# Filling the constant rows of the stacked q and k operands in a hand-synchronised macaron layer

A Trainium2 kernel in raw Bass, reviewed for correctness before it was run.

## The reference

~~~python
import numpy as np
import jax
import jax.numpy as jnp
def _softmax(x, axis=-1):
    return jax.nn.softmax(x, axis=axis)
def _gelu(x):
    return jax.nn.gelu(x, approximate=True)
def _silu(x):
    return jax.nn.silu(x)
def _sigmoid(x):
    return jax.nn.sigmoid(x)
def _layernorm(x, axis=-1, eps=1e-05):
    m = jnp.mean(x, axis=axis, keepdims=True)
    v = jnp.var(x, axis=axis, keepdims=True)
    return (x - m) / jnp.sqrt(v + eps)
def _scatter_add(tgt, idx, src, axis=0):
    return tgt.at[idx].add(src)
def _segment_sum(src, seg, n):
    return jax.ops.segment_sum(src, seg, n)
kernel_name = 'mk_macaron_d1_jaxref_r8_245403'
def setup_inputs(seed: int=0):
    np.random.seed(seed)
    _w = jnp.asarray
    def _L0_attn_setup():
        import jax, jax.numpy as jnp
        import numpy as np
        HIDDEN = 128
        N_HEADS = 16
        D_HEAD = HIDDEN // N_HEADS
        def _rope(q, k):
            B, H, N, d = q.shape
            inv_freq = 1.0 / 10000.0 ** (jnp.arange(0, d, 2, dtype=jnp.float32) / d)
            pos = jnp.arange(N, dtype=jnp.float32)
            thetas = pos[:, None] * inv_freq[None, :]
            cos, sin = (jnp.cos(thetas), jnp.sin(thetas))
            def rot(x):
                xp = x.reshape(B, H, N, d // 2, 2)
                xx, xy = (xp[..., 0], xp[..., 1])
                rx = xx * cos - xy * sin
                ry = xx * sin + xy * cos
                return jnp.stack([rx, ry], axis=-1).reshape(B, H, N, d)
            return (rot(q), rot(k))
        key = jax.random.key(seed)
        ks = jax.random.split(key, 9)
        B, N, Hd = (4, 256, HIDDEN)
        s = 1.0 / np.sqrt(Hd)
        return {'x': jax.random.normal(ks[0], (B, N, Hd), jnp.float32), 'Wq': jax.random.normal(ks[1], (Hd, Hd), jnp.float32) * s, 'bq': jax.random.normal(ks[2], (Hd,), jnp.float32) * 0.02, 'Wk': jax.random.normal(ks[3], (Hd, Hd), jnp.float32) * s, 'bk': jax.random.normal(ks[4], (Hd,), jnp.float32) * 0.02, 'Wv': jax.random.normal(ks[5], (Hd, Hd), jnp.float32) * s, 'bv': jax.random.normal(ks[6], (Hd,), jnp.float32) * 0.02, 'Wo': jax.random.normal(ks[7], (Hd, Hd), jnp.float32) * s, 'bo': jax.random.normal(ks[8], (Hd,), jnp.float32) * 0.02}
    _L0_attn_in = _L0_attn_setup()
    def _L0_ffn_setup():
        import jax, jax.numpy as jnp
        import numpy as np
        EPS = 1e-05
        def _quantize(W):
            gamma = jnp.mean(jnp.abs(W))
            return jnp.clip(jnp.round(W / (gamma + EPS)), -1.0, 1.0)
        key = jax.random.key(seed)
        k_x, k_w1, k_b1, k_w2, k_b2 = jax.random.split(key, 5)
        n_embd = 128
        d_ff = 4 * n_embd
        B, S = (4, 512)
        bound1 = 1.0 / np.sqrt(n_embd)
        bound2 = 1.0 / np.sqrt(d_ff)
        x = jax.random.normal(k_x, (B, S, n_embd), dtype=jnp.float32)
        W1 = jax.random.uniform(k_w1, (d_ff, n_embd), jnp.float32, -bound1, bound1)
        b1 = jax.random.uniform(k_b1, (d_ff,), jnp.float32, -bound1, bound1)
        W2 = jax.random.uniform(k_w2, (n_embd, d_ff), jnp.float32, -bound2, bound2)
        b2 = jax.random.uniform(k_b2, (n_embd,), jnp.float32, -bound2, bound2)
        return {'x': x, 'W1': W1, 'b1': b1, 'W2': W2, 'b2': b2}
    _L0_ffn_in = _L0_ffn_setup()
    _d = {'L0_attn_x': _L0_attn_in['x'], 'L0_attn_Wq': _L0_attn_in['Wq'], 'L0_attn_bq': _L0_attn_in['bq'], 'L0_attn_Wk': _L0_attn_in['Wk'], 'L0_attn_bk': _L0_attn_in['bk'], 'L0_attn_Wv': _L0_attn_in['Wv'], 'L0_attn_bv': _L0_attn_in['bv'], 'L0_attn_Wo': _L0_attn_in['Wo'], 'L0_attn_bo': _L0_attn_in['bo'], 'L0_ffn_W1': _L0_ffn_in['W1'], 'L0_ffn_b1': _L0_ffn_in['b1'], 'L0_ffn_W2': _L0_ffn_in['W2'], 'L0_ffn_b2': _L0_ffn_in['b2']}
    _x0 = _d['L0_attn_x']
    _d['L0_attn_x'] = jax.random.normal(jax.random.fold_in(jax.random.key(seed), 1), (8, 512, 128), dtype=_x0.dtype)
    del _x0
    return _d
def reference(L0_attn_x, L0_attn_Wq, L0_attn_bq, L0_attn_Wk, L0_attn_bk, L0_attn_Wv, L0_attn_bv, L0_attn_Wo, L0_attn_bo, L0_ffn_W1, L0_ffn_b1, L0_ffn_W2, L0_ffn_b2):
    def _L0_attn_ref(x, Wq, bq, Wk, bk, Wv, bv, Wo, bo):
        import jax, jax.numpy as jnp
        import numpy as np
        HIDDEN = 128
        N_HEADS = 16
        D_HEAD = HIDDEN // N_HEADS
        def _rope(q, k):
            B, H, N, d = q.shape
            inv_freq = 1.0 / 10000.0 ** (jnp.arange(0, d, 2, dtype=jnp.float32) / d)
            pos = jnp.arange(N, dtype=jnp.float32)
            thetas = pos[:, None] * inv_freq[None, :]
            cos, sin = (jnp.cos(thetas), jnp.sin(thetas))
            def rot(x):
                xp = x.reshape(B, H, N, d // 2, 2)
                xx, xy = (xp[..., 0], xp[..., 1])
                rx = xx * cos - xy * sin
                ry = xx * sin + xy * cos
                return jnp.stack([rx, ry], axis=-1).reshape(B, H, N, d)
            return (rot(q), rot(k))
        B, N, _ = x.shape
        H, d = (N_HEADS, D_HEAD)
        q = (x @ Wq.T + bq).reshape(B, N, H, d).transpose(0, 2, 1, 3)
        k = (x @ Wk.T + bk).reshape(B, N, H, d).transpose(0, 2, 1, 3)
        v = (x @ Wv.T + bv).reshape(B, N, H, d).transpose(0, 2, 1, 3)
        q, k = _rope(q, k)
        scores = jnp.einsum('bhnd,bhmd->bhnm', q, k) / jnp.sqrt(jnp.asarray(d, x.dtype))
        attn = jax.nn.softmax(scores, axis=-1)
        out = jnp.einsum('bhnm,bhmd->bhnd', attn, v)
        out = out.transpose(0, 2, 1, 3).reshape(B, N, H * d)
        return out @ Wo.T + bo
    def _L0_ffn_ref(x, W1, b1, W2, b2):
        import jax, jax.numpy as jnp
        import numpy as np
        EPS = 1e-05
        def _quantize(W):
            gamma = jnp.mean(jnp.abs(W))
            return jnp.clip(jnp.round(W / (gamma + EPS)), -1.0, 1.0)
        Wq1 = _quantize(W1)
        Wq2 = _quantize(W2)
        h = jax.nn.relu(jnp.einsum('bsd,fd->bsf', x, Wq1) + b1)
        out = jnp.einsum('bsf,df->bsd', h, Wq2) + b2
        return out
    x = L0_attn_x
    x = x + 0.5 * _L0_ffn_ref(_layernorm(x, axis=-1), L0_ffn_W1, L0_ffn_b1, L0_ffn_W2, L0_ffn_b2)
    x = x + _L0_attn_ref(_layernorm(x, axis=-1), L0_attn_Wq, L0_attn_bq, L0_attn_Wk, L0_attn_bk, L0_attn_Wv, L0_attn_bv, L0_attn_Wo, L0_attn_bo)
    x = x + 0.5 * _L0_ffn_ref(_layernorm(x, axis=-1), L0_ffn_W1, L0_ffn_b1, L0_ffn_W2, L0_ffn_b2)
    return x
_drawn_inputs = setup_inputs
def setup_inputs(seed=0):
    import zlib
    import numpy as np
    out = dict(_drawn_inputs(seed))
    spreads = {}
    factors = {'L0_attn_Wq': 8.0,
     'L0_attn_bq': 8.0,
     'L0_attn_Wk': 8.0,
     'L0_attn_bk': 8.0,
     'L0_attn_Wv': 7.37,
     'L0_attn_bv': 33.914,
     'L0_attn_Wo': 8.0,
     'L0_attn_bo': 200.0,
     'L0_ffn_b1': 8.0,
     'L0_ffn_b2': 59.625}
    for name, (base, spread) in spreads.items():
        noise = np.random.default_rng([zlib.crc32(name.encode()), seed]).standard_normal(out[name].shape)
        drawn = base * np.exp(spread * noise) if base else spread * noise
        out[name] = jnp.asarray(drawn.astype(out[name].dtype))
    for name, factor in factors.items():
        out[name] = (out[name] * factor).astype(out[name].dtype)
    return out
~~~

## The kernel before

This version failed with a data race:

~~~text
RaceCondition: Serialization hazard (Pool instruction with Q7 core 2 writing SBUF partitions 32-47 then Pool instruction with Q7 core 0 writing SBUF partitions 32-47): the earlier instruction is Pool instruction #12 and engine Pool is only synchronized with Pool instructions through #7 when the current instruction issues; two Q7 cores both reading, or both writing, the same 16 SBUF partitions at the same time can corrupt data and hang the Pool engine (seen on trn2 hardware). Make the Pool engine wait for the earlier instruction's completion before it issues the current one.
Earlier instruction:
I-6020 :  PL TensorTensor wait:S[x0_landed]>=16 out=[dt.float32@xb_ffn1_set:[[512, 128], [1, 512]]] in=[dt.float32@resid_set:[[4096, 128], [1, 512]], dt.float32@b2_half_set:[[128, 128], [0, 4], [1, 128]]] op=AluOpType.add  update:S[xb_ffn1_ready]++1
Current instruction:
I-6021 :  PL Memset out=[dt.float32@k_stack_set+262144:[[8192, 3], [1, 8192]]] mode=Const constant=3212836864  update:S[stack_rows_filled]++1
~~~

~~~python
from contextlib import ExitStack
import numpy as np
import concourse.bass as bass
from concourse import mybir
ALU = mybir.AluOpType
ACT = mybir.ActivationFunctionType
AX_X = mybir.AxisListType.X
F32 = mybir.dt.float32
F32R = mybir.dt.float32r
F16 = mybir.dt.float16
BF16 = mybir.dt.bfloat16
P = 128
B, S, D = 8, 512, 128
H = 16
DH = D // H
F = 512
T = S // P
FT = F // P
QUAD = 4
NQ = H // QUAD
NPAIR = H // 2
PARTS = 2
PROD = PARTS * PARTS * DH
ROWS_MAX = PROD + 1
ROWS_EXP = ROWS_MAX + PARTS
STEPS = NPAIR * T
QSTEPS = 2 * T
ALL_STEPS = B * STEPS
ALL_QUADS = B * NQ
LEAD = 12
PV_LAG = 3
RING = 4
UNITS = 3
WIN = 48
ODD = 16
LN_EPS = 1e-5
Q_EPS = 1e-5
SCALE = float(DH) ** -0.5
STACK_LANDED = 16 * 8
ROPE_STEPS = 5
SPLIT_STEPS = 2
CONST_DMAS = 10
AHEAD = {"ffn1": 2, "proj": 1, "post": -1, "core": 0}
SIDE = {
    0: ("attn_T", 0, "proj"), 1: ("k", 0, "proj"), 2: ("q", 0, "proj"),
    3: ("heads_T", 1, "post"), 4: ("v", 0, "proj"), 5: ("max_T", 1, "core"),
    6: ("out_T", 0, "post"), 7: ("ffn1_T", 0, "ffn1"), 8: ("out", 0, "post"),
    9: ("ffn1_up", 0, "ffn1"), 10: ("ffn1_up", 1, "ffn1"), 11: ("ffn1_up", 2, "ffn1"), 12: ("ffn1_up", 3, "ffn1"),
    13: ("max_T", 2, "core"),
    14: ("ffn1_down", 0, "ffn1"), 15: ("ffn1_down", 1, "ffn1"), 16: ("ffn1_down", 2, "ffn1"), 17: ("ffn1_down", 3, "ffn1"),
    18: ("ffn2_T", 0, "post"), 19: ("heads_T", 0, "core"),
    20: ("ffn2_up", 0, "post"), 21: ("max_T", 3, "core"),
    22: ("ffn2_up", 1, "post"), 23: ("ffn2_up", 2, "post"), 24: ("ffn2_up", 3, "post"),
    25: ("ffn2_down", 0, "post"), 26: ("ffn2_down", 1, "post"), 27: ("ffn2_down", 2, "post"), 28: ("ffn2_down", 3, "post"),
    29: ("max_T", 4, "core"),
}
STATS = {0: ("ffn1", "ffn1"), 9: ("ffn2", "post"), 18: ("attn", "ffn1")}
def on(kind, b):
    return {"ffn1": b + 2 < B, "proj": b + 1 < B, "post": b > 0, "core": b < B}[kind]
def side_of(b, n):
    name, arg, kind = SIDE.get(n, (None, None, None))
    if name is None or not on(kind, b):
        return None
    if name == "max_T":
        quad = b * NQ + arg
        return (name, 0, quad, 0) if quad < ALL_QUADS else None
    return (name, arg, b + AHEAD[kind], 0)
def heads_copied_at(b, n):
    if n == 2 and b > 0:
        return b * 2 - 1
    if n == 18 and b < B:
        return b * 2
    return None
def ffn_uses(n, j, banks):
    return ([(f"{n}_T", 0, j, banks[0])] + [(f"{n}_up", f, j, banks[(1 + f) % 3]) for f in range(FT)]
            + [(f"{n}_down", t, j, banks[(1 + FT) % 3]) for t in range(T)])
PROLOGUE = (ffn_uses("ffn1", 0, (0, 1, 2)) + [("attn_T", 0, 0, 0), ("k", 0, 0, 1), ("q", 0, 0, 2), ("v", 0, 0, 0)]
            + ffn_uses("ffn1", 1, (1, 2, 0)))
EPILOGUE = ([("heads_T", 1, B - 1, 0), ("out_T", 0, B - 1, 1), ("out", 0, B - 1, 2)]
            + ffn_uses("ffn2", B - 1, (0, 1, 2)))
FILL = {("ffn1_T", 0, 0): 4, ("ffn1_up", 0, 0): 8, ("attn_T", 0, 0): 20, ("k", 0, 0): 6, ("v", 0, 0): 6,
        ("ffn1_up", 0, 1): 6, ("ffn1_down", 0, 1): 4}
FILL_FIRST = 20
FILL_BEFORE_MAX = 24
FILL_BETWEEN_MAX = 2
FILL_BEFORE_EXP = 16
TAIL_FILL = {("out_T", 0): 6, ("out", 0): 6, ("ffn2_T", 0): 30, ("ffn2_up", 0): 10, ("ffn2_down", 0): 6}
def max_use(k):
    return k if k < LEAD else LEAD + 2 * (k - LEAD) + 1
def exp_use(n):
    return LEAD + (2 * n if n < ALL_STEPS - LEAD else n + ALL_STEPS - LEAD)
def user_of(use):
    if use < LEAD:
        return "max", use
    n, half = divmod(use - LEAD, 2)
    if n < ALL_STEPS - LEAD:
        return ("max", n + LEAD) if half else ("exp", n)
    return "exp", use - LEAD - (ALL_STEPS - LEAD)
def wait(engine, semaphore, value):
    if value > 0:
        engine.wait_ge(semaphore, value)
def macaron_layer(nc, x, wq, bq, wk, bk, wv, bv, wo, bo, w1, b1, w2, b2, ident, rope_cos, rope_sin, out):
    with ExitStack() as ctx:
        def sb(name, shape, dt=F32):
            return ctx.enter_context(nc.sbuf_tensor(name, shape, dt))
        def psum(name, shape, dt=F32):
            return ctx.enter_context(nc.psum_tensor(name, shape, dt))
        def sem(name):
            return ctx.enter_context(nc.semaphore(name))
        resid = sb("resid", [P, B * T, D])
        probs = sb("probs", [P, RING, QUAD, S])
        q_stack = sb("q_stack", [P, 2, NPAIR, S], F32R)
        k_stack = sb("k_stack", [P, 2, NPAIR, S], F32R)
        v_heads = sb("v_heads", [P, 2, T * NPAIR, WIN])
        hidden = sb("hidden", [P, FT, S])
        w1_raw = sb("w1_raw", [P, F])
        w2_raw = sb("w2_raw", [P, FT, D])
        w1_q = sb("w1_q", [P, F], F16)
        w2_q = sb("w2_q", [P, FT, D])
        w_proj = sb("w_proj", [P, 4, D])
        b1_col = sb("b1_col", [P, FT])
        bqk_col = sb("bqk_col", [P, 2])
        rows = sb("rows", [P, 3, D])
        b2_half = sb("b2_half", [P, 1, D])
        bv_rows = sb("bv_rows", [P, T, D])
        ident_f = sb("ident_f", [P, P])
        ones_f = sb("ones_f", [P, P])
        cos_t = sb("cos_t", [P, S])
        sin_t = sb("sin_t", [P, S])
        abs_sum = sb("abs_sum", [P, 2])
        thr = sb("thr", [P, 3, 2])
        minus_half = sb("minus_half", [P, T])
        normed = {n: sb(f"normed_{n}", [P, T, D]) for n in ("ffn1", "attn", "ffn2")}
        stats = {n: sb(f"stats_{n}", [P, T, 6]) for n in normed}
        mean_var = {n: sb(f"mean_var_{n}", [P, T, 2]) for n in normed}
        var_eps = {n: sb(f"var_eps_{n}", [P, T]) for n in normed}
        rstd = {n: sb(f"rstd_{n}", [P, T]) for n in normed}
        xb = {n: sb(f"xb_{n}", [P, T, D]) for n in ("ffn1", "out", "ffn2")}
        is_low, is_high = (xb[n][:].rearrange("p t d -> p (t d)") for n in ("out", "ffn2"))
        x_hi = sb("x_hi", [P, S], F16)
        x_lo = sb("x_lo", [P, S], F16)
        x_T = sb("x_T", [P, S])
        qk = {n: sb(f"{n}_32", [P, S]) for n in "qk"}
        qk_swap = {n: sb(f"{n}_swap", [P, S]) for n in "qk"}
        qk_parts = {n: sb(f"{n}_parts", [P, PARTS, S], F32R) for n in "qk"}
        rope_a = {n: sb(f"rope_a_{n}", [P, S]) for n in "qk"}
        rope_b = {n: sb(f"rope_b_{n}", [P, S]) for n in "qk"}
        maxima = sb("maxima", [P, 2, 2, QSTEPS])
        max_parts = sb("max_parts", [P, 2, PARTS, QSTEPS], F32R)
        max_T = sb("max_T", [2 * PARTS * QSTEPS, P])
        heads = sb("heads", [P, S])
        sums_inv = sb("sums_inv", [P, T, NPAIR])
        attn_out = sb("attn_out", [P, T, 2, NPAIR * DH])
        attn_T = sb("attn_T", [P, S])
        unit = psum("unit", [P, UNITS, 2, S])
        heads_acc = psum("heads_acc", [P, S])
        side = psum("side", [P, S])
        scratch = {n: nc.dram_tensor(f"{n}_scratch", [2, PARTS, 2, DH, NPAIR, S], F32, kind="Internal").ap() for n in "qk"}
        s_x0 = sem("x0_landed")
        s_x = sem("x_landed")
        s_ident = sem("ident_landed")
        s_w1 = sem("w1_landed")
        s_w2 = sem("w2_landed")
        s_b1 = sem("b1_landed")
        s_const = sem("consts_landed")
        s_minus_half = sem("minus_half_set")
        s_ones = sem("ones_set")
        s_rows_fill = sem("stack_rows_filled")
        s_v_fill = sem("v_heads_filled_with_constants")
        s_bv = sem("bv_rows_ready")
        s_b2 = sem("b2_landed")
        s_b2h = sem("b2_half_ready")
        s_abs = sem("abs_sum_ready")
        s_gamma = sem("gamma_in_psum")
        s_thr = sem("thresholds_done")
        s_wq = sem("weights_quantised")
        s_stats = {n: sem(f"stats_done_{n}") for n in normed}
        s_var = {n: sem(f"var_ready_{n}") for n in normed}
        s_vareps = {n: sem(f"var_eps_ready_{n}") for n in normed}
        s_rstd = {n: sem(f"rstd_ready_{n}") for n in normed}
        s_normed = {n: sem(f"normed_{n}_ready") for n in normed}
        s_xb = {n: sem(f"xb_{n}_ready") for n in xb}
        s_T = {n: sem(f"normed_T_{n}_in_psum") for n in normed}
        s_hi = {n: sem(f"x_hi_{n}_ready") for n in ("ffn1", "ffn2")}
        s_lo = {n: sem(f"x_lo_{n}_ready") for n in ("ffn1", "ffn2")}
        s_up = {n: sem(f"up_{n}_in_psum") for n in ("ffn1", "ffn2")}
        s_hid = {n: sem(f"hidden_{n}_ready") for n in ("ffn1", "ffn2")}
        s_down = {n: sem(f"down_{n}_in_psum") for n in ("ffn1", "ffn2")}
        s_x1 = sem("x1_ready")
        s_x2 = sem("x2_ready")
        s_y = sem("y_ready")
        s_xT = sem("x_T_ready")
        s_qk_psum = {n: sem(f"{n}_in_psum") for n in "qk"}
        s_qk = {n: sem(f"{n}_32_ready") for n in "qk"}
        s_swap = {n: sem(f"{n}_swap_landed") for n in "qk"}
        s_rope = {n: sem(f"{n}_rope_steps") for n in "qk"}
        s_scratch = {n: sem(f"{n}_scratch_landed") for n in "qk"}
        s_stack = sem("stack_landed")
        s_v_psum = sem("v_in_psum")
        s_v = sem("v_heads_filled")
        s_scores = sem("scores_in_psum")
        s_max = sem("maxima_done")
        s_split = sem("max_split_steps")
        s_maxT_psum = sem("max_T_in_psum")
        s_maxT = sem("max_T_ready")
        s_maxrow = sem("max_rows_landed")
        s_scoresT = sem("scores_T_in_psum")
        s_exp = sem("probs_ready")
        s_pv = sem("heads_acc_steps")
        s_heads = sem("heads_ready")
        s_headsT = sem("heads_T_in_psum")
        s_inv = sem("sums_inv_ready")
        s_attn = sem("attn_out_ready")
        s_outT_psum = sem("attn_T_in_psum")
        s_outT = sem("attn_T_ready")
        s_out_psum = sem("out_in_psum")
        s_stored = sem("y_stored")
        def bank_of(b):
            return side[:] if b == 0 else unit[:, UNITS - 1, b - 1, :]
        def tokens_of(b):
            return bank_of(b).rearrange("p (t d) -> p t d", t=T)
        def unit_of(use):
            return unit[:, use % UNITS, :, :]
        def unit_free(use):
            if use < UNITS:
                return None
            what, n = user_of(use - UNITS)
            return (s_max if what == "max" else s_exp), n + 1
        def bank_taken(name, arg, index, _):
            if name == "max_T":
                return s_maxT, index + 1
            if name == "heads_T":
                return s_attn, index * 2 + arg + 1
            if name in ("q", "k"):
                return s_qk[name], index + 1
            if name in ("ffn1_up", "ffn2_up"):
                return s_hid[name[:4]], index * FT + (arg + 1)
            if name in ("ffn1_T", "ffn2_T"):
                return s_lo[name[:4]], index + 1
            return {"attn_T": s_xT, "v": s_v, "out_T": s_outT, "out": s_x2,
                    "ffn1_down": s_x1, "ffn2_down": s_y}[name], index + 1
        def stacked(j, g):
            return (j + 1 + (j > 0 or g > 0)) * STACK_LANDED if j >= 0 else 0
        block = ctx.enter_context(nc.Block())
        def batch_rows(j):
            return resid[:, j * T:(j + 1) * T, :]
        def rotate_begin(engine, n, j):
            done = j * ROPE_STEPS
            engine.wait_ge(s_qk[n], j + 1)
            wait(engine, s_rope[n], done)
            engine.tensor_tensor(rope_a[n][:], qk[n][:], cos_t[:], ALU.mult).then_inc(s_rope[n], 1)
        def rotate_end(engine, n, j):
            done = j * ROPE_STEPS
            engine.wait_ge(s_swap[n], (j + 1) * 32)
            engine.tensor_tensor(rope_b[n][:], qk_swap[n][:], sin_t[:], ALU.mult).then_inc(s_rope[n], 1)
            engine.wait_ge(s_rope[n], done + 2)
            engine.tensor_tensor(rope_a[n][:], rope_a[n][:], rope_b[n][:], ALU.add).then_inc(s_rope[n], 1)
            engine.wait_ge(s_rope[n], done + 3)
            wait(engine, s_scratch[n], j * 16 * PARTS)
            engine.tensor_scalar(qk_parts[n][:, 0, :], rope_a[n][:], 1.0, 0.0, ALU.mult, ALU.add).then_inc(s_rope[n], 1)
            engine.wait_ge(s_rope[n], done + 4)
            engine.tensor_tensor(qk_parts[n][:, 1, :], rope_a[n][:], qk_parts[n][:, 0, :].bitcast(F32),
                                 ALU.subtract).then_inc(s_rope[n], 1)
        @block.sync
        def _(sp):
            sp.dma_start(resid[:, 0:T, :], x[0].rearrange("(p t) d -> p t d", t=T)).then_inc(s_x0, 16)
            sp.dma_start(ident_f[:], ident).then_inc(s_ident, 16)
            sp.dma_start(b1_col[:], b1).then_inc(s_b1, 16)
            sp.dma_start(rows[:, 2, :], b2.partition_broadcast(P)).then_inc(s_b2, 16)
            for n, w in enumerate((wq, wk, wv, wo)):
                sp.dma_start(w_proj[:, n, :], w).then_inc(s_const, 16)
            for n, bias in enumerate((bq, bk)):
                sp.dma_start(bqk_col[:, n:n + 1], bias).then_inc(s_const, 16)
            sp.dma_start(cos_t[:], rope_cos).then_inc(s_const, 16)
            sp.dma_start(sin_t[:], rope_sin).then_inc(s_const, 16)
            for n, bias in enumerate((bv, bo)):
                sp.dma_start(rows[:, n, :], bias.partition_broadcast(P)).then_inc(s_const, 16)
            for j in range(1, B):
                sp.dma_start(resid[:, j * T:(j + 1) * T, :], x[j].rearrange("(p t) d -> p t d", t=T)).then_inc(s_x, 16)
            def swap(n, j):
                sp.wait_ge(s_qk[n], j + 1)
                sp.dma_start(qk_swap[n][0:P:2, :], qk[n][1:P:2, :]).then_inc(s_swap[n], 16)
                sp.dma_start(qk_swap[n][1:P:2, :], qk[n][0:P:2, :]).then_inc(s_swap[n], 16)
            def to_scratch(n, j):
                wait(sp, s_stack, stacked(j - 2, NQ - 1))
                for c in range(PARTS):
                    sp.wait_ge(s_rope[n], j * ROPE_STEPS + ROPE_STEPS - PARTS + c + 1)
                    sp.dma_start(scratch[n][j % 2, c].rearrange("e d h t -> h (e d) t"),
                                 qk_parts[n][:, c, :].bitcast(F32)).then_inc(s_scratch[n], 16)
            def stack(j, hs):
                for n in "qk":
                    sp.wait_ge(s_scratch[n], (j + 1) * 16 * PARTS)
                wait(sp, s_scoresT, (j - 1) * STEPS)
                for e in range(2):
                    for c in range(PARTS):
                        rows_c = slice(64 * e + PARTS * DH * c, 64 * e + PARTS * DH * (c + 1))
                        part = scratch["q"][j % 2, c, e, :, hs, :].rearrange("d h t -> d (h t)")
                        part = bass.AP(part.tensor, part.offset, [[0, PARTS]] + [list(y) for y in part.ap])
                        sp.dma_start(q_stack[rows_c, j % 2, hs, :].bitcast(F32).rearrange("p h t -> p (h t)"),
                                     part).then_inc(s_stack, 16)
                        parts = scratch["k"][j % 2, :, e, :, hs, :].rearrange("c d h t -> c d (h t)")
                        sp.dma_start(k_stack[rows_c, j % 2, hs, :].bitcast(F32).rearrange("p h t -> p (h t)"),
                                     parts).then_inc(s_stack, 16)
            def max_row(quad):
                g = quad % NQ
                sp.wait_ge(s_maxT, quad + 1)
                for e in range(2):
                    sp.dma_start(q_stack[64 * e + ROWS_MAX:64 * e + ROWS_EXP, quad // NQ % 2, g * 2:(g + 1) * 2, :].bitcast(F32),
                                 max_T[e * PARTS * QSTEPS:(e + 1) * PARTS * QSTEPS, :]).then_inc(s_maxrow, 16)
            sp.wait_ge(s_rows_fill, 4)
            swap("k", 0)
            swap("q", 0)
            to_scratch("k", 0)
            to_scratch("q", 0)
            stack(0, slice(0, 2))
            stack(0, slice(2, NPAIR))
            max_row(0)
            for b in range(B + 1):
                if on("proj", b):
                    swap("k", b + 1)
                    swap("q", b + 1)
                if b < B:
                    max_row(b * NQ + 1)
                if on("proj", b):
                    to_scratch("k", b + 1)
                    to_scratch("q", b + 1)
                if b < B:
                    max_row(b * NQ + 2)
                if on("proj", b):
                    stack(b + 1, slice(0, NPAIR))
                if b < B:
                    max_row(b * NQ + 3)
                if on("proj", b):
                    max_row((b + 1) * NQ)
                if b > 0:
                    sp.wait_ge(s_y, b)
                    sp.dma_start(out[b - 1].rearrange("(p t) d -> p t d", t=T), batch_rows(b - 1)).then_inc(s_stored, 16)
            sp.wait_ge(s_stored, 16 * B)
        @block.tensor
        def _(pe):
            def scores_of(k):
                if k >= ALL_STEPS:
                    return
                quad, r = divmod(k, QSTEPS)
                pair = (quad % NQ) * 2 + r // T
                t = r % T
                if r == 0:
                    pe.wait_ge(s_stack, stacked(*divmod(quad, NQ)))
                if (free := unit_free(max_use(k))) is not None:
                    pe.wait_ge(*free)
                to = unit_of(max_use(k))
                for e in range(2):
                    part = slice(64 * e, 64 * e + ROWS_MAX)
                    mm = pe.matmul(to[:, e, :], q_stack[part, quad // NQ % 2, pair, t * P:(t + 1) * P],
                                   k_stack[part, quad // NQ % 2, pair, :],
                                   start=True, stop=True)
                mm.then_inc(s_scores, 1)
            def scores_T_of(n):
                quad, r = divmod(n, QSTEPS)
                pair = (quad % NQ) * 2 + r % 2
                kt = r // 2
                if r == 0:
                    pe.wait_ge(s_maxrow, (quad + 1) * 32)
                pe.wait_ge(*unit_free(exp_use(n)))
                to = unit_of(exp_use(n))
                for e in range(2):
                    part = slice(64 * e, 64 * e + ROWS_EXP)
                    mm = pe.matmul(to[:, e, :], k_stack[part, quad // NQ % 2, pair, kt * P:(kt + 1) * P],
                                   q_stack[part, quad // NQ % 2, pair, :],
                                   start=True, stop=True)
                mm.then_inc(s_scoresT, 1)
            def values(burst):
                quad, kt = divmod(burst, T)
                b, g = divmod(quad, NQ)
                half, odd = divmod(g, 2)
                pe.wait_ge(s_exp, 2 * (burst + 1))
                if kt == 0 and not odd:
                    pe.wait_ge(s_v, b + 1)
                    wait(pe, s_heads, quad // 2)
                for j in range(QUAD):
                    at = (kt * 2 + half) * QUAD + j
                    mm = pe.matmul(heads_acc[32 * j:32 * j + 32, :], v_heads[:, b % 2, at, ODD * odd:ODD * odd + 32],
                                   probs[:, burst % RING, j, :], start=(kt == 0 and not odd), stop=(kt == T - 1 and odd == 1))
                mm.then_inc(s_pv, 1)
            held = [None, None, None]
            def side_work(use):
                if use is None:
                    return
                name, arg, index, b = use
                if held[b] is not None and not (name.endswith("_down") and arg):
                    pe.wait_ge(*bank_taken(*held[b]))
                held[b] = use
                to = bank_of(b)
                which = name.split("_")[0]
                if name == "max_T":
                    pe.wait_ge(s_split, (index + 1) * SPLIT_STEPS)
                    pe.transpose(to[0:2 * PARTS * QSTEPS, 0:P], max_parts[:].bitcast(F32).rearrange("p e c n -> p (e c n)"),
                                 ident_f[:]).then_inc(s_maxT_psum, 1)
                elif name == "heads_T":
                    pe.wait_ge(s_heads, index * 2 + arg + 1)
                    for t in range(T):
                        mm = pe.transpose(to[:, t * P:(t + 1) * P], heads[:, t * P:(t + 1) * P], ident_f[:])
                    mm.then_inc(s_headsT, 1)
                elif name == "out_T":
                    pe.wait_ge(s_attn, (index + 1) * 2)
                    for t in range(T):
                        mm = pe.transpose(to[:, t * P:(t + 1) * P], attn_out[:, t, :, :].rearrange("p g d -> p (g d)"), ident_f[:])
                    mm.then_inc(s_outT_psum, 1)
                elif name in ("ffn1_T", "attn_T", "ffn2_T"):
                    pe.wait_ge(s_normed[which], (index + 1) * T)
                    for t in range(T):
                        mm = pe.transpose(to[:, t * P:(t + 1) * P], normed[which][:, t, :], ident_f[:])
                    mm.then_inc(s_T[which], 1)
                elif name in ("q", "k"):
                    pe.wait_ge(s_xT, index + 1)
                    pe.matmul(to, w_proj[:, "qk".index(name), :], x_T[:], start=True, stop=True).then_inc(s_qk_psum[name], 1)
                elif name in ("v", "out"):
                    lhs, w = (x_T, 2) if name == "v" else (attn_T, 3)
                    pe.wait_ge(s_xT if name == "v" else s_outT, index + 1)
                    for t in range(T):
                        mm = pe.matmul(to[:, t * P:(t + 1) * P], lhs[:, t * P:(t + 1) * P], w_proj[:, w, :],
                                       start=True, stop=True)
                    mm.then_inc(s_v_psum if name == "v" else s_out_psum, 1)
                elif name.endswith("_up"):
                    pe.wait_ge(s_lo[which], index + 1)
                    for n, part in enumerate((x_hi, x_lo)):
                        mm = pe.matmul(to, w1_q[:, arg * P:(arg + 1) * P], part[:], start=(n == 0), stop=(n == 1))
                    mm.then_inc(s_up[which], 1)
                elif name.endswith("_down"):
                    if arg == 0:
                        pe.wait_ge(s_hid[which], (index + 1) * FT)
                    for n in range(FT):
                        mm = pe.matmul(to[:, arg * P:(arg + 1) * P], hidden[:, n, arg * P:(arg + 1) * P],
                                       w2_q[:, n, :], start=(n == 0), stop=(n == FT - 1))
                    if arg == T - 1:
                        mm.then_inc(s_down[which], 1)
            def fill(count):
                some = ones_f[:].bitcast(BF16)
                for _ in range(count):
                    pe.matmul(heads_acc[:, 0:2 * P], some[:, 0:P], some, start=True, stop=True)
            pe.wait_ge(s_ones, 1)
            fill(FILL_FIRST)
            pe.wait_ge(s_abs, 2)
            pe.matmul(side[:, 0:2], ones_f[:], abs_sum[:], start=True, stop=True).then_inc(s_gamma, 1)
            pe.wait_ge(s_thr, 1)
            pe.wait_ge(s_ident, 16)
            for use in PROLOGUE:
                if use[:3] == ("ffn1_up", 0, 0):
                    pe.wait_ge(s_wq, 1)
                if use[:3] == ("ffn1_down", 0, 0):
                    pe.wait_ge(s_wq, 2)
                if use[0] == "k":
                    pe.wait_ge(s_const, 16 * CONST_DMAS)
                fill(FILL.get(use[:3], 0))
                side_work(use)
            fill(FILL_BEFORE_MAX)
            pe.wait_ge(s_rows_fill, 4)
            pe.wait_ge(*bank_taken(*held[1]))
            pe.wait_ge(*bank_taken(*held[2]))
            for k in range(LEAD):
                if k == LEAD - 2:
                    side_work(("max_T", 0, 0, 0))
                scores_of(k)
                fill(FILL_BETWEEN_MAX)
            fill(FILL_BEFORE_EXP)
            pe.wait_ge(s_v_fill, 2)
            for n in range(ALL_STEPS + 2):
                if n < ALL_STEPS:
                    scores_T_of(n)
                scores_of(n + LEAD)
                if n < ALL_STEPS:
                    side_work(side_of(*divmod(n, STEPS)))
                if n >= PV_LAG and (n - PV_LAG) % 2 == 0:
                    values((n - PV_LAG) // 2)
            held[1] = held[2] = None
            pe.wait_ge(s_exp, ALL_STEPS)
            for use in EPILOGUE:
                if use[0] != "heads_T":
                    fill(TAIL_FILL.get(use[:2], 0))
                side_work(use)
        @block.scalar
        def _(act):
            def side_part(use):
                if use is None:
                    return
                name, arg, index, b = use
                of = bank_of(b)
                which = name.split("_")[0]
                if name == "max_T":
                    act.wait_ge(s_maxT_psum, index + 1)
                    wait(act, s_maxrow, index * 32)
                    act.activation(max_T[:], of[0:2 * PARTS * QSTEPS, 0:P], ACT.Copy).then_inc(s_maxT, 1)
                elif name == "attn_T":
                    act.wait_ge(s_T["attn"], index + 1)
                    act.activation(x_T[:], of, ACT.Copy).then_inc(s_xT, 1)
                elif name in ("ffn1_T", "ffn2_T"):
                    act.wait_ge(s_T[which], index + 1)
                    act.activation(x_hi[:], of, ACT.Copy).then_inc(s_hi[which], 1)
                elif name in ("q", "k"):
                    act.wait_ge(s_qk_psum[name], index + 1)
                    wait(act, s_rope[name], index * ROPE_STEPS)
                    n = "qk".index(name)
                    act.activation(qk[name][:], of, ACT.Identity, bias=bqk_col[:, n:n + 1]).then_inc(s_qk[name], 1)
                elif name.endswith("_up"):
                    act.wait_ge(s_up[which], index * FT + (arg + 1))
                    act.activation(hidden[:, arg, :], of, ACT.Relu, bias=b1_col[:, arg:arg + 1]).then_inc(s_hid[which], 1)
                elif name == "out_T":
                    act.wait_ge(s_outT_psum, index + 1)
                    act.activation(attn_T[:], of, ACT.Copy).then_inc(s_outT, 1)
            def exps(n):
                burst, pp = divmod(n, 2)
                if pp == 0:
                    wait(act, s_pv, burst - RING + 1)
                act.wait_ge(s_scoresT, n + 1)
                act.activation(probs[:, burst % RING, 2 * pp:2 * pp + 2, :], unit_of(exp_use(n)), ACT.Exp,
                               scale=SCALE).then_inc(s_exp, 1)
            def take_heads(half):
                act.wait_ge(s_pv, (half + 1) * 2 * T)
                wait(act, s_headsT, half)
                act.activation(heads[:], heads_acc[:], ACT.Copy).then_inc(s_heads, 1)
            act.dma_start(w1_raw[:], w1).then_inc(s_w1, 16)
            act.dma_start(w2_raw[:], w2.rearrange("(n p) d -> p n d", p=P)).then_inc(s_w2, 16)
            act.wait_ge(s_w1, 16)
            act.activation(hidden[:, 0, :], w1_raw[:], ACT.Abs, accum_out=abs_sum[:, 0:1]).then_inc(s_abs, 1)
            act.wait_ge(s_w2, 16)
            act.activation(hidden[:, 1, :], w2_raw[:].rearrange("p n d -> p (n d)"), ACT.Abs,
                           accum_out=abs_sum[:, 1:2]).then_inc(s_abs, 1)
            act.wait_ge(s_b1, 16)
            for use in PROLOGUE:
                if use[0] == "k":
                    act.wait_ge(s_const, 16 * CONST_DMAS)
                side_part(use)
            side_part(("max_T", 0, 0, 0))
            for n in range(ALL_STEPS):
                b, step = divmod(n, STEPS)
                if (half := heads_copied_at(b, step)) is not None:
                    take_heads(half)
                exps(n)
                side_part(side_of(b, step))
            take_heads(B * 2 - 1)
            for use in EPILOGUE:
                side_part(use)
        @block.vector
        def _(dve):
            def ln_stats(n, j):
                if n == "ffn1":
                    dve.wait_ge(*((s_x0, 16) if j == 0 else (s_x, 16 * (B - 1))))
                else:
                    dve.wait_ge(s_x1 if n == "attn" else s_x2, j + 1)
                for t in range(T):
                    dve.bn_stats(stats[n][:, t, :], resid[:, j * T + t, :]).then_inc(s_stats[n], 1)
                dve.wait_ge(s_stats[n], (j + 1) * T)
                wait(dve, s_normed[n], j * T)
                for t in range(T):
                    dve.bn_aggr(mean_var[n][:, t, :], stats[n][:, t, :]).then_inc(s_var[n], 1)
            def max_of(k):
                if k >= ALL_STEPS:
                    return
                quad, r = divmod(k, QSTEPS)
                dve.wait_ge(s_scores, k + 1)
                if r == 0:
                    wait(dve, s_split, (quad - 1) * SPLIT_STEPS)
                dve.tensor_reduce(maxima[:, quad % 2, :, r], unit_of(max_use(k)), AX_X, ALU.max).then_inc(s_max, 1)
            def side_part(use):
                if use is None:
                    return
                name, arg, index, b = use
                which = name.split("_")[0]
                if name == "heads_T":
                    half = index * 2 + arg
                    per_head = bank_of(b).rearrange("p (t h c) -> p t h c", t=T, c=ODD)
                    dve.wait_ge(s_headsT, half + 1)
                    dve.reciprocal(sums_inv[:], per_head[:, :, :, DH]).then_inc(s_inv, 1)
                    dve.wait_ge(s_inv, half + 1)
                    dve.tensor_tensor(attn_out[:, :, arg, :].rearrange("p t (h c) -> p t h c", c=DH), per_head[:, :, :, 0:DH],
                                      sums_inv[:].unsqueeze(3).to_broadcast([P, T, NPAIR, DH]), ALU.mult).then_inc(s_attn, 1)
                elif name in ("ffn1_T", "ffn2_T"):
                    dve.wait_ge(s_hi[which], index + 1)
                    dve.tensor_tensor(x_lo[:], bank_of(b), x_hi[:], ALU.subtract).then_inc(s_lo[which], 1)
                elif name == "v":
                    dve.wait_ge(s_v_psum, index + 1)
                    wait(dve, s_pv, (index - 1) * (NQ * T))
                    to = v_heads[:, index % 2, :, :].rearrange("p h (k c) -> p h k c", c=ODD)[:, :, 0:3:2, 0:DH]
                    dve.tensor_tensor(to, bank_of(b).rearrange("p (h k c) -> p h k c", k=2, c=DH),
                                      bv_rows[:].rearrange("p t (h k c) -> p (t h) k c", k=2, c=DH), ALU.add).then_inc(s_v, 1)
                elif name == "out":
                    dve.wait_ge(s_out_psum, index + 1)
                    dve.wait_ge(s_xb["out"], index + 1)
                    dve.tensor_tensor(batch_rows(index), tokens_of(b), xb["out"][:], ALU.add).then_inc(s_x2, 1)
                elif name.endswith("_down") and arg == T - 1:
                    dve.wait_ge(s_down[which], index + 1)
                    dve.wait_ge(s_xb[which], index + 1)
                    dve.tensor_tensor(batch_rows(index), tokens_of(b), xb[which][:], ALU.add)\
                       .then_inc(s_x1 if which == "ffn1" else s_y, 1)
            dve.memset(ones_f[:], 1.0).then_inc(s_ones, 1)
            dve.memset(minus_half[:], -0.5).then_inc(s_minus_half, 1)
            ln_stats("ffn1", 0)
            dve.wait_ge(s_b2, 16)
            dve.tensor_scalar(b2_half[:], rows[:, 2:3, :], 0.5, None, ALU.mult).then_inc(s_b2h, 1)
            dve.wait_ge(s_gamma, 1)
            dve.tensor_scalar(thr[:, 0, :], side[:, 0:2], 1.0 / (F * D), Q_EPS, ALU.mult, ALU.add).then_inc(s_thr, 1)
            dve.wait_ge(s_thr, 1)
            dve.tensor_scalar(thr[:, 1, :], thr[:, 0, :], 0.5, None, ALU.mult).then_inc(s_thr, 1)
            dve.tensor_scalar(thr[:, 2, :], thr[:, 0, :], -0.5, None, ALU.mult).then_inc(s_thr, 1)
            dve.wait_ge(s_thr, 3)
            dve.tensor_scalar(is_low, w1_raw[:], thr[:, 2, 0:1], None, ALU.is_lt).then_inc(s_thr, 1)
            dve.wait_ge(s_thr, 4)
            dve.scalar_tensor_tensor(out=w1_q[:], in0=w1_raw[:], scalar=thr[:, 1, 0:1], in1=is_low,
                                     op0=ALU.is_gt, op1=ALU.subtract).then_inc(s_wq, 1)
            side_part(PROLOGUE[0])
            dve.wait_ge(s_wq, 1)
            w2_flat = w2_raw[:].rearrange("p n d -> p (n d)")
            dve.tensor_scalar(is_low, w2_flat, thr[:, 2, 1:2], 0.5, ALU.is_lt, ALU.mult).then_inc(s_thr, 1)
            dve.tensor_scalar(is_high, w2_flat, thr[:, 1, 1:2], 0.5, ALU.is_gt, ALU.mult).then_inc(s_thr, 1)
            dve.wait_ge(s_thr, 6)
            dve.tensor_tensor(w2_q[:].rearrange("p n d -> p (n d)"), is_high, is_low, ALU.subtract).then_inc(s_wq, 1)
            for use in PROLOGUE[1:]:
                if use[0] == "v":
                    dve.wait_ge(s_const, 16 * CONST_DMAS)
                    dve.tensor_copy(bv_rows[:], rows[:, 0:1, :].to_broadcast([P, T, D])).then_inc(s_bv, 1)
                    rotate_begin(dve, "k", 0)
                    dve.wait_ge(s_v_fill, 2)
                    dve.wait_ge(s_bv, 1)
                side_part(use)
                if use[0] == "v":
                    rotate_end(dve, "k", 0)
                if use[0] == "ffn1_down" and use[1] == T - 1:
                    ln_stats("attn", use[2])
                    if use[2] == 0:
                        ln_stats("ffn1", 1)
            for k in range(LEAD):
                max_of(k)
            for n in range(ALL_STEPS):
                b, step = divmod(n, STEPS)
                max_of(n + LEAD)
                side_part(side_of(b, step))
                which, kind = STATS.get(step, (None, None))
                if which is not None and on(kind, b):
                    ln_stats(which, b + AHEAD[kind])
            for use in EPILOGUE:
                side_part(use)
                if use[0] == "out":
                    ln_stats("ffn2", B - 1)
        @block.gpsimd
        def _(pool):
            def ln_apply(n, j):
                pool.wait_ge(s_var[n], (j + 1) * T)
                wait(pool, s_rstd[n], j)
                pool.tensor_scalar(var_eps[n][:], mean_var[n][:, :, 1], LN_EPS, None, ALU.add).then_inc(s_vareps[n], 1)
                pool.wait_ge(s_vareps[n], j + 1)
                wait(pool, s_normed[n], j * T)
                pool.tensor_tensor(rstd[n][:], var_eps[n][:], minus_half[:], ALU.pow).then_inc(s_rstd[n], 1)
                pool.wait_ge(s_rstd[n], j + 1)
                wait(pool, s_T[n], j)
                for t in range(T):
                    pool.tensor_scalar(normed[n][:, t, :], resid[:, j * T + t, :], mean_var[n][:, t, 0:1],
                                       rstd[n][:, t:t + 1], ALU.subtract, ALU.mult).then_inc(s_normed[n], 1)
            def add_bias(n, j):
                before, used, bias = {"ffn1": (None, s_x1, b2_half[:]), "out": (s_x1, s_x2, rows[:, 1:2, :]),
                                      "ffn2": (s_x2, s_y, b2_half[:])}[n]
                if before is None:
                    pool.wait_ge(*((s_x0, 16) if j == 0 else (s_x, 16 * (B - 1))))
                else:
                    pool.wait_ge(before, j + 1)
                wait(pool, used, j)
                pool.tensor_tensor(xb[n][:], batch_rows(j), bias.to_broadcast([P, T, D]), ALU.add).then_inc(s_xb[n], 1)
            def split_max(quad):
                pool.wait_ge(s_max, (quad + 1) * QSTEPS)
                wait(pool, s_maxT_psum, quad)
                whole = maxima[:, quad % 2, :, :]
                pool.tensor_scalar(max_parts[:, :, 0, :], whole, 1.0, 0.0, ALU.mult, ALU.add).then_inc(s_split, 1)
                pool.wait_ge(s_split, quad * SPLIT_STEPS + 1)
                pool.tensor_tensor(max_parts[:, :, 1, :], whole, max_parts[:, :, 0, :].bitcast(F32),
                                   ALU.subtract).then_inc(s_split, 1)
            pool.wait_ge(s_minus_half, 1)
            ln_apply("ffn1", 0)
            pool.wait_ge(s_b2h, 1)
            add_bias("ffn1", 0)
            for e in range(2):
                pool.memset(k_stack[64 * e + PROD:64 * e + ROWS_EXP, :, :, :].bitcast(F32), -1.0).then_inc(s_rows_fill, 1)
                pool.memset(q_stack[64 * e + PROD:64 * e + ROWS_MAX, :, :, :].bitcast(F32), 0.0).then_inc(s_rows_fill, 1)
            pool.memset(v_heads[:], 0.0).then_inc(s_v_fill, 1)
            pool.wait_ge(s_v_fill, 1)
            pool.memset(v_heads[:].rearrange("p b h w -> p (b h) w")[:, :, DH:WIN:2 * ODD], 1.0).then_inc(s_v_fill, 1)
            ln_apply("attn", 0)
            ln_apply("ffn1", 1)
            rotate_begin(pool, "q", 0)
            rotate_end(pool, "q", 0)
            add_bias("ffn1", 1)
            ln_apply("attn", 1)
            split_max(0)
            for b in range(B + 1):
                if on("ffn1", b):
                    ln_apply("ffn1", b + 2)
                if on("post", b) and b < B:
                    add_bias("out", b - 1)
                if on("proj", b):
                    rotate_begin(pool, "k", b + 1)
                if b < B:
                    split_max(b * NQ + 1)
                if on("proj", b):
                    rotate_end(pool, "k", b + 1)
                    rotate_begin(pool, "q", b + 1)
                    rotate_end(pool, "q", b + 1)
                if b == B:
                    add_bias("out", b - 1)
                if on("post", b):
                    ln_apply("ffn2", b - 1)
                if b < B:
                    split_max(b * NQ + 2)
                if on("ffn1", b):
                    add_bias("ffn1", b + 2)
                if on("post", b):
                    add_bias("ffn2", b - 1)
                if b < B:
                    split_max(b * NQ + 3)
                if on("ffn1", b):
                    ln_apply("attn", b + 2)
                if on("proj", b):
                    split_max((b + 1) * NQ)
def kernel(**inputs):
    import concourse.bacc as bacc
    from concourse.bass_utils import run_bass_kernel_spmd
    def given(name, transpose=False):
        a = np.asarray(inputs[name])
        return np.ascontiguousarray(a.T if transpose else a)
    order = np.arange(D).reshape(2, 2, QUAD, DH).transpose(0, 2, 1, 3).reshape(-1)
    position = (np.arange(P)[None, :] * T + np.arange(T)[:, None]).reshape(-1).astype(np.float32)
    channel = np.arange(D) % DH
    inv_freq = (1.0 / np.float32(10000.0) ** (np.arange(0, DH, 2, dtype=np.float32) / np.float32(DH))).astype(np.float32)
    theta = (position[None, :] * inv_freq[channel // 2][:, None]).astype(np.float32)
    sign = np.where(channel % 2 == 0, -1.0, 1.0).astype(np.float32)[:, None]
    arrays = {
        "x": given("L0_attn_x"),
        "wq": given("L0_attn_Wq", True), "bq": given("L0_attn_bq").reshape(D, 1),
        "wk": given("L0_attn_Wk", True), "bk": given("L0_attn_bk").reshape(D, 1),
        "wv": np.ascontiguousarray(given("L0_attn_Wv", True)[:, order]), "bv": np.ascontiguousarray(given("L0_attn_bv")[order]),
        "wo": np.ascontiguousarray(given("L0_attn_Wo", True)[order, :]), "bo": given("L0_attn_bo"),
        "w1": given("L0_ffn_W1", True), "b1": np.ascontiguousarray(given("L0_ffn_b1").reshape(FT, P).T),
        "w2": given("L0_ffn_W2", True), "b2": given("L0_ffn_b2"),
        "ident": np.eye(P, dtype=np.float32),
        "rope_cos": np.cos(theta), "rope_sin": sign * np.sin(theta),
    }
    nc = bacc.Bacc("TRN2", target_bir_lowering=False, num_devices=1)
    args = [nc.dram_tensor(f"in_{n}", a.shape, mybir.dt.from_np(a.dtype), kind="ExternalInput").ap()
            for n, a in arrays.items()]
    out = nc.dram_tensor("out_y", (B, S, D), F32, kind="ExternalOutput").ap()
    macaron_layer(nc, *args, out)
    r = run_bass_kernel_spmd(nc, [{f"in_{n}": a for n, a in arrays.items()}], core_ids=[0])
    return r.results[0]["out_y"]
~~~

## The change

The stacked operands `q_stack` and `k_stack` need constant rows beside the rotary products: -1 in three k rows and 0 in one q row of each half, so that the transposed score matmul subtracts the row maximum. VectorE now sets the values once in two small tiles, `minus_rows` and `zero_row`. Four DMAs from the ScalarE queue then broadcast them over both buffers and all head pairs. This takes the partial-partition memsets off GpSimd, where different Q7 cores were writing the same 16 partitions.

~~~diff
--- before.py
+++ after.py
@@ -144,8 +144,10 @@
         qk_swap = {n: sb(f"{n}_swap", [P, S]) for n in "qk"}
         qk_parts = {n: sb(f"{n}_parts", [P, PARTS, S], F32R) for n in "qk"}
         rope_a = {n: sb(f"rope_a_{n}", [P, S]) for n in "qk"}
         rope_b = {n: sb(f"rope_b_{n}", [P, S]) for n in "qk"}
+        minus_rows = sb("minus_rows", [ROWS_EXP - PROD, S])
+        zero_row = sb("zero_row", [1, S])
         maxima = sb("maxima", [P, 2, 2, QSTEPS])
         max_parts = sb("max_parts", [P, 2, PARTS, QSTEPS], F32R)
         max_T = sb("max_T", [2 * PARTS * QSTEPS, P])
         heads = sb("heads", [P, S])
@@ -164,8 +166,9 @@
         s_b1 = sem("b1_landed")
         s_const = sem("consts_landed")
         s_minus_half = sem("minus_half_set")
         s_ones = sem("ones_set")
+        s_row_values = sem("stack_row_values_set")
         s_rows_fill = sem("stack_rows_filled")
         s_v_fill = sem("v_heads_filled_with_constants")
         s_bv = sem("bv_rows_ready")
         s_b2 = sem("b2_landed")
@@ -306,9 +309,9 @@
                 sp.wait_ge(s_maxT, quad + 1)
                 for e in range(2):
                     sp.dma_start(q_stack[64 * e + ROWS_MAX:64 * e + ROWS_EXP, quad // NQ % 2, g * 2:(g + 1) * 2, :].bitcast(F32),
                                  max_T[e * PARTS * QSTEPS:(e + 1) * PARTS * QSTEPS, :]).then_inc(s_maxrow, 16)
-            sp.wait_ge(s_rows_fill, 4)
+            sp.wait_ge(s_rows_fill, 64)
             swap("k", 0)
             swap("q", 0)
             to_scratch("k", 0)
             to_scratch("q", 0)
@@ -453,9 +456,9 @@
                     pe.wait_ge(s_const, 16 * CONST_DMAS)
                 fill(FILL.get(use[:3], 0))
                 side_work(use)
             fill(FILL_BEFORE_MAX)
-            pe.wait_ge(s_rows_fill, 4)
+            pe.wait_ge(s_rows_fill, 64)
             pe.wait_ge(*bank_taken(*held[1]))
             pe.wait_ge(*bank_taken(*held[2]))
             for k in range(LEAD):
                 if k == LEAD - 2:
@@ -519,8 +522,13 @@
                 wait(act, s_headsT, half)
                 act.activation(heads[:], heads_acc[:], ACT.Copy).then_inc(s_heads, 1)
             act.dma_start(w1_raw[:], w1).then_inc(s_w1, 16)
             act.dma_start(w2_raw[:], w2.rearrange("(n p) d -> p n d", p=P)).then_inc(s_w2, 16)
+            act.wait_ge(s_row_values, 2)
+            for tile, values, count in ((k_stack, minus_rows, ROWS_EXP - PROD), (q_stack, zero_row, 1)):
+                for e in range(2):
+                    to = tile[64 * e + PROD:64 * e + PROD + count, :, :, :].bitcast(F32).rearrange("p b h t -> p (b h) t")
+                    act.dma_start(to, values[:].unsqueeze(1).to_broadcast([count, 2 * NPAIR, S])).then_inc(s_rows_fill, 16)
             act.wait_ge(s_w1, 16)
             act.activation(hidden[:, 0, :], w1_raw[:], ACT.Abs, accum_out=abs_sum[:, 0:1]).then_inc(s_abs, 1)
             act.wait_ge(s_w2, 16)
             act.activation(hidden[:, 1, :], w2_raw[:].rearrange("p n d -> p (n d)"), ACT.Abs,
@@ -592,8 +600,10 @@
                     dve.wait_ge(s_xb[which], index + 1)
                     dve.tensor_tensor(batch_rows(index), tokens_of(b), xb[which][:], ALU.add)\
                        .then_inc(s_x1 if which == "ffn1" else s_y, 1)
             dve.memset(ones_f[:], 1.0).then_inc(s_ones, 1)
+            dve.memset(minus_rows[:], -1.0).then_inc(s_row_values, 1)
+            dve.memset(zero_row[:], 0.0).then_inc(s_row_values, 1)
             dve.memset(minus_half[:], -0.5).then_inc(s_minus_half, 1)
             ln_stats("ffn1", 0)
             dve.wait_ge(s_b2, 16)
             dve.tensor_scalar(b2_half[:], rows[:, 2:3, :], 0.5, None, ALU.mult).then_inc(s_b2h, 1)
@@ -675,11 +685,8 @@
             pool.wait_ge(s_minus_half, 1)
             ln_apply("ffn1", 0)
             pool.wait_ge(s_b2h, 1)
             add_bias("ffn1", 0)
-            for e in range(2):
-                pool.memset(k_stack[64 * e + PROD:64 * e + ROWS_EXP, :, :, :].bitcast(F32), -1.0).then_inc(s_rows_fill, 1)
-                pool.memset(q_stack[64 * e + PROD:64 * e + ROWS_MAX, :, :, :].bitcast(F32), 0.0).then_inc(s_rows_fill, 1)
             pool.memset(v_heads[:], 0.0).then_inc(s_v_fill, 1)
             pool.wait_ge(s_v_fill, 1)
             pool.memset(v_heads[:].rearrange("p b h w -> p (b h) w")[:, :, DH:WIN:2 * ODD], 1.0).then_inc(s_v_fill, 1)
             ln_apply("attn", 0)
~~~

## The check

The check is the build for the chip, then a run in the instruction-level simulator with its race detector on. The run must end, and the outputs must be finite and agree with the reference within bounds. The ways it can end:

A. it passes
B. a data race: two accesses to the same memory (SBUF, PSUM or DRAM) that nothing orders, a PSUM bank conflict among them
C. a semaphore race: a wait that different increments can meet, or an increment or clear that is not ordered with a wait and can change what the wait sees
D. deadlock or hang: instructions wait on each other for ever, whether the build finds the cycle, the simulator stops, or the run times out
E. NaN or inf turns up in an output or on the way
F. wrong values: finite, but they differ from the reference by more than the check allows
G. a read of memory that was never written or still holds another tile's data, or an access out of bounds
H. the build refuses the kernel: no space, an operand or instruction that the hardware rules do not allow, or a check of the builder such as low-precision accumulation
I. the chip stops the program with an error

## The review, before the run

**The reported hazard.** The memsets that started at partitions 32 and 96 are gone. Every remaining Pool instruction (`ln_apply`, `add_bias`, `rotate_*`, `split_max`, the two `v_heads` memsets) covers partitions 0-127. Each Q7 core therefore stays on its own 16 partitions. The dependent `v_heads` memset still has `pool.wait_ge(s_v_fill, 1)`.

**New source tiles.** DVE writes `minus_rows` and `zero_row`, each with `.then_inc(s_row_values, 1)`. ACT waits for 2, the total, before it issues the DMAs. Nothing rewrites the tiles. DVE reaches both memsets without any wait, so ACT cannot block there.

**Fill DMAs.**
- PROD = 32, ROWS_MAX = 33, ROWS_EXP = 35. k gets rows 32-34 and 96-98; q gets rows 32 and 96.
- `stack` writes rows 0-31 and 64-95. `max_row` writes q rows 33-34 and 97-98. No rows overlap.
- The destination is [count, 16, 512] after the (b h) merge, whose strides 4096 and 512 are mergeable. The source is [count, 16 with step 0, 512]. Both are F32, so there is no cast, and a broadcast source is legal.
- Four DMAs add 64 to `s_rows_fill`. SP and PE both wait for 64, so no partial wait exists. PE waits before the first `scores_of`.

**Space.** The SBUF tensors sum to about 206,250 bytes per partition, including 4,096 new ones. About 212,990 are usable. PSUM is 6 + 1 + 1 = 8 banks, unchanged.

**Code the earlier run never reached.** That run stopped at the Pool instruction after #12, so the rest was traced as well.
- `unit` banks: `scores_T_of(n)` waits for max n+10, and `scores_of(n+12)` waits for exp n-1. Both match the ring of three.
- `probs`: the wait `burst - RING + 1` frees the slot. Values bursts run 0-127.
- `heads_acc`: `take_heads` waits for 8 bursts per half, and the next `start` waits for `s_heads`. Tail fills come after the last `heads_T`, which waits for that copy.
- `side`: each new use waits for `bank_taken` of the previous holder. Epilogue banks 1 and 2 wait for `s_exp` at ALL_STEPS.
- Rope: five increments per batch, with waits at done+2, +3 and +4. `qk_parts` reuse waits for `s_scratch`, and `qk` reuse waits for `s_rope`.
- `max_T`, `max_parts`, `maxima`: guarded by `s_maxrow`, `s_maxT_psum` and `s_split`.
- `v_heads`: reuse waits for (index-1)*16 bursts, and the constants are covered by `s_v_fill` 2.
- Deadlock: the SP order (swap, max_row, to_scratch, max_row, stack) agrees with the Pool, PE and ACT order at every SIDE step. No cycle was found.

**Least trusted place: `s_stack`.** `stack(0, slice(0, 2))` and `stack(0, slice(2, NPAIR))` issue 16 DMAs back to back with no effective wait between them. For quad 0, PE waits for `stacked(0, 0)` = 128 of a possible 256. The Trainium skill's DMA page says completions on one queue are not FIFO, so 128 does not strictly prove that the first eight landed. Every other shared DMA semaphore is waited at its full total or ordered by a later wait. From 256 on, `s_stack` is exact too, because `stack(1)` follows `max_row(2)`, which follows PE's wait. A checker that treats same-queue DMAs as unordered would object here. One that takes them in queue order would not. The diff does not touch this pattern, which sits in a heavily tuned schedule.

**Numerics.** -1 and 0 are exact in float32r. Row 32 contributes 0 × -1 = 0. Rows 33-34 subtract the two parts of the maximum, as before. No row read by either score matmul is left unwritten.

Apart from the `s_stack` doubt, every suspicion is closed by a line of code. That doubt lowers the confidence without outweighing the rest.

Chances: A 0.56, B 0.15, C 0.15, D 0.03, E 0.01, F 0.04, G 0.02, H 0.03, I 0.01.

Forecast: A.

## The result

The version failed with a semaphore race.

~~~text
SemaphoreRace: PE (I-614) waits for semaphore $164 stack_landed >= 128, which can be met by SP (I-90) (incremented it to 16), SP (I-91) (incremented it to 32), SP (I-92) (incremented it to 48), SP (I-93) (incremented it to 64), SP (I-94) (incremented it to 80), SP (I-95) (incremented it to 96), SP (I-96) (incremented it to 112), SP (I-97) (incremented it to 128) and also by SP (I-94) (incremented it to 80), SP (I-95) (incremented it to 96), SP (I-96) (incremented it to 112), SP (I-97) (incremented it to 128), SP (I-100) (incremented it to 144), SP (I-101) (incremented it to 160), SP (I-102) (incremented it to 176), SP (I-103) (incremented it to 192): on hardware the wait may pass after either.
~~~

## The repair

A later version passed the same check. Against the failing version:

~~~diff
--- before.py
+++ after.py
@@ -198,7 +198,8 @@
         s_swap = {n: sem(f"{n}_swap_landed") for n in "qk"}
         s_rope = {n: sem(f"{n}_rope_steps") for n in "qk"}
         s_scratch = {n: sem(f"{n}_scratch_landed") for n in "qk"}
-        s_stack = sem("stack_landed")
+        s_stack_first = sem("first_quad_landed")
+        s_stack = [sem(f"stack_landed_{k}") for k in ("even", "odd")]
         s_v_psum = sem("v_in_psum")
         s_v = sem("v_heads_filled")
         s_scores = sem("scores_in_psum")
@@ -243,7 +244,7 @@
             return {"attn_T": s_xT, "v": s_v, "out_T": s_outT, "out": s_x2,
                     "ffn1_down": s_x1, "ffn2_down": s_y}[name], index + 1
         def stacked(j, g):
-            return (j + 1 + (j > 0 or g > 0)) * STACK_LANDED if j >= 0 else 0
+            return (s_stack_first, STACK_LANDED) if j == 0 and g == 0 else (s_stack[j % 2], (j // 2 + 1) * STACK_LANDED)
         block = ctx.enter_context(nc.Block())
         def batch_rows(j):
             return resid[:, j * T:(j + 1) * T, :]
@@ -285,12 +286,13 @@
                 sp.dma_start(qk_swap[n][0:P:2, :], qk[n][1:P:2, :]).then_inc(s_swap[n], 16)
                 sp.dma_start(qk_swap[n][1:P:2, :], qk[n][0:P:2, :]).then_inc(s_swap[n], 16)
             def to_scratch(n, j):
-                wait(sp, s_stack, stacked(j - 2, NQ - 1))
+                if j > 1:
+                    sp.wait_ge(*stacked(j - 2, NQ - 1))
                 for c in range(PARTS):
                     sp.wait_ge(s_rope[n], j * ROPE_STEPS + ROPE_STEPS - PARTS + c + 1)
                     sp.dma_start(scratch[n][j % 2, c].rearrange("e d h t -> h (e d) t"),
                                  qk_parts[n][:, c, :].bitcast(F32)).then_inc(s_scratch[n], 16)
-            def stack(j, hs):
+            def stack(j, hs, landed):
                 for n in "qk":
                     sp.wait_ge(s_scratch[n], (j + 1) * 16 * PARTS)
                 wait(sp, s_scoresT, (j - 1) * STEPS)
@@ -300,10 +302,10 @@
                         part = scratch["q"][j % 2, c, e, :, hs, :].rearrange("d h t -> d (h t)")
                         part = bass.AP(part.tensor, part.offset, [[0, PARTS]] + [list(y) for y in part.ap])
                         sp.dma_start(q_stack[rows_c, j % 2, hs, :].bitcast(F32).rearrange("p h t -> p (h t)"),
-                                     part).then_inc(s_stack, 16)
+                                     part).then_inc(landed, 16)
                         parts = scratch["k"][j % 2, :, e, :, hs, :].rearrange("c d h t -> c d (h t)")
                         sp.dma_start(k_stack[rows_c, j % 2, hs, :].bitcast(F32).rearrange("p h t -> p (h t)"),
-                                     parts).then_inc(s_stack, 16)
+                                     parts).then_inc(landed, 16)
             def max_row(quad):
                 g = quad % NQ
                 sp.wait_ge(s_maxT, quad + 1)
@@ -315,8 +317,8 @@
             swap("q", 0)
             to_scratch("k", 0)
             to_scratch("q", 0)
-            stack(0, slice(0, 2))
-            stack(0, slice(2, NPAIR))
+            stack(0, slice(0, 2), s_stack_first)
+            stack(0, slice(2, NPAIR), s_stack[0])
             max_row(0)
             for b in range(B + 1):
                 if on("proj", b):
@@ -330,7 +332,7 @@
                 if b < B:
                     max_row(b * NQ + 2)
                 if on("proj", b):
-                    stack(b + 1, slice(0, NPAIR))
+                    stack(b + 1, slice(0, NPAIR), s_stack[(b + 1) % 2])
                 if b < B:
                     max_row(b * NQ + 3)
                 if on("proj", b):
@@ -348,7 +350,7 @@
                 pair = (quad % NQ) * 2 + r // T
                 t = r % T
                 if r == 0:
-                    pe.wait_ge(s_stack, stacked(*divmod(quad, NQ)))
+                    pe.wait_ge(*stacked(*divmod(quad, NQ)))
                 if (free := unit_free(max_use(k))) is not None:
                     pe.wait_ge(*free)
                 to = unit_of(max_use(k))
~~~

## Why

**The lines.** SP issues the first batch's stack DMAs in two calls, one after the other:

`stack(0, slice(0, 2))`
`stack(0, slice(2, NPAIR))`

Each call loops over two `e` and two `c` and issues one q and one k DMA per trip. That is 8 DMAs, each ending in `.then_inc(s_stack, 16)`, so 128 per call.

The second call does not wait for the first. Its `s_scratch` waits ask for `(j + 1) * 16 * PARTS` = 32, which the first call has already met. Its wait `wait(sp, s_scoresT, (j - 1) * STEPS)` has a negative value, which the helper skips. All 16 DMAs can be in flight together on one semaphore that will reach 256.

For quad 0, PE runs `pe.wait_ge(s_stack, stacked(*divmod(quad, NQ)))`. `stacked(0, 0)` is (0 + 1 + 0) × 128 = 128. No other wait in the kernel asks this semaphore for 128, so I-614 is the wait of the first `scores_of`.

**The message.** I-90 to I-97 raise the count in program order to 16 … 128, so they are the eight DMAs of the first call. I-100 to I-103 raise it to 144 … 192, so they are the first four of the second call. The alternative set is I-94 to I-97 with I-100 to I-103, which is also eight increments and also 128.

In loop order the missing I-90 to I-93 are the `e` = 0 DMAs of the first call. They write rows 0-31 of `q_stack` and `k_stack` for pairs 0 and 1, which the score matmuls of quad 0 read. So 128 does not identify the data that PE needs.

**Origin.** The reviewed change did not write these lines; they stand in the earlier version too. That run ended on the Pool hazard. With the partial-partition memsets gone, this run got as far as the stack wait. The new fill DMAs, `s_row_values` and the 64 on `s_rows_fill` have no part in the message, and the repair leaves them alone.

**What removes it.** The added `s_stack_first = sem("first_quad_landed")`, the call `stack(0, slice(0, 2), s_stack_first)` and the `j == 0 and g == 0` branch of `stacked` do it. Only eight DMAs ever increment `s_stack_first`, and PE waits for their full total of 128. No other DMA can stand in for a missing one, so this cures the fault and does not merely quiet the check.

Quads 1 to 3 now wait for `s_stack[0]` at 128. The first call's rows stay covered because PE has passed the `s_stack_first` wait earlier in its own order. The changed wait in `to_scratch` is safe for scratch slot 0: SP by then has passed `max_row` waits that depend on PE's quad 0 scores.

The `landed` parameter and the tuple form of `stacked` are plumbing.

**Not settled.** The even/odd split of `s_stack` is not shown to be needed. With one semaphore, `stack(1)` is issued after `max_row(2)`. That waits for `s_maxT` at 3, hence for quad 2's scores, hence for PE's wait at 256 for quad 1. `stack(2)` follows `max_row(6)` in the same way. A smaller repair to try would be `s_stack_first` with a single `s_stack` counting (j + 1) × 128 (not run). The tool reported one wait, so whether it would have objected to a later one is unknown. The evidence also does not show why the checker listed that particular alternative set.

## On a chip

It could do harm: PE could read rows 0-31 of `q_stack` and `k_stack` for the first scores before their data landed, giving wrong row maxima without an error. This rests on the Trainium skill's DMA page, which says completion is not FIFO per issuing engine and reports stale data on trn2 when two DMAs in flight shared one semaphore. This kernel was not run on a chip.

## The review in hindsight

The review named the cause and chose another letter. It located the two `stack(0, …)` calls, counted 128 of a possible 256, and wrote that "128 does not strictly prove that the first eight landed." It then gave C 0.15 and forecast A.

The step that went wrong was: "A checker that treats same-queue DMAs as unordered would object here. One that takes them in queue order would not." The question was left open although the rule the review had just cited settles it for the hardware. The same page goes further, asking for one semaphore per in-flight slot and reporting stale reads without it.

The counterweight was "The diff does not touch this pattern, which sits in a heavily tuned schedule." Tuning is not a run. The review's own heading, "Code the earlier run never reached", already said that nothing had tested this wait.

The statement that "From 256 on, `s_stack` is exact too" agrees with the ordering traced above, though no run isolates it. The checks of the fill DMAs and of the other shared DMA semaphores were right: the repair leaves those lines alone and passes.

## What to carry to other kernels

For every DMA semaphore, compare the awaited value with everything that may have been issued on it by then. Issue order on one queue is no substitute, so check that groups which are awaited separately and can be in flight together do not share a semaphore. When a run stopped early, treat the unchanged code beyond that point as untested, however settled it looks.
